# A change to a kernel

A Trainium2 kernel in raw Bass. Each change is traced through the code before it is run; then its result is given, and at the end why.

## The inputs

From the reference program:

~~~python
kernel_name = 'mk_flamingo_gated_d1_seqx_r4_4e4fe0'
~~~

The reference program's inputs, by name, type and shape:

~~~text
x: float32 [2, 1024, 256]
ctx_768: float32 [2, 64, 192]
g_xattn: float32 [1]
g_ffn: float32 [1]
L0_xattn_g_x: float32 [256]
L0_xattn_b_x: float32 [256]
L0_xattn_g_c: float32 [192]
L0_xattn_b_c: float32 [192]
L0_xattn_Wq: float32 [256, 1024]
L0_xattn_Wk: float32 [192, 1024]
L0_xattn_Wv: float32 [192, 1024]
L0_xattn_Wo: float32 [1024, 256]
L0_ffn_router_w: float32 [256, 8]
L0_ffn_router_b: float32 [8]
L0_ffn_w1: float32 [8, 256, 512]
L0_ffn_b1: float32 [8, 512]
L0_ffn_w2: float32 [8, 512, 256]
L0_ffn_b2: float32 [8, 256]
L0_ffn_sw1: float32 [2, 256, 512]
L0_ffn_sb1: float32 [2, 512]
L0_ffn_sw2: float32 [2, 512, 256]
L0_ffn_sb2: float32 [2, 256]
~~~

## The kernel

This version passes the check below. Parts that the changes do not touch are left out, as marked.

~~~python
import numpy as np
import concourse.bass as bass
from concourse import mybir
from contextlib import ExitStack
F32 = mybir.dt.float32
F32R = mybir.dt.float32r
I32 = mybir.dt.int32
U32 = mybir.dt.uint32
ALU = mybir.AluOpType
ACT = mybir.ActivationFunctionType
AX = mybir.AxisListType
P = 128
BATCH, SEQ, D = 2, 1024, 256
TOK = BATCH * SEQ
NT = TOK // P
TPB = SEQ // P
KD = D // P
H, DH, CTX, CDIM = 16, 64, 64, 192
NPAIR = H // 2
HJ = H * CTX
KC, CK = 2, CDIM // 2
E, S, HID = 8, 2, 512
# ... lines 23 to 32 left out
TPS = SUB // P
# ... lines 34 to 36 left out
BANK = 512
INNER = H * DH
# ... lines 39 to 45 stand in the diff
GROUP_OUT = 4
NAME_TILES = (E - 1) * NT + SLOT_TILES
NAME = 3
IN_FLIGHT = 4
BACK = 4
# ... lines 51 to 53 left out
def build(nc, x, ctx, g_xattn, g_ffn, g_x, b_x, g_c, b_c, Wq, Wk, Wv, Wo,
          router_w, router_b, w1, b1, w2, b2, sw1, sb1, sw2, sb2, out):
    st = ExitStack()
    with st:
        def sb(name, shape, dt=F32):
            return st.enter_context(nc.sbuf_tensor(name, shape, dt))
        def sem(name):
            return st.enter_context(nc.semaphore(name))
        psum = st.enter_context(nc.psum_tensor("psum", [P, 8 * BANK], F32))
        bank = [psum[:, i * BANK:(i + 1) * BANK] for i in range(8)]
# ... lines 64 to 67 left out
        HT_WORDS, W_WORDS, SW_WORDS = SHC * SUB, E * HC * D, S * KD * HID
        AT_X = 0
        AT_COLS = AT_X + NT * D
        AT_Y = AT_COLS + 2 * KD * SUB
        AT_YT = AT_Y + 2 * KC * INNER
        AT_W = AT_YT + KD * TOK
        AT_SW = AT_W + 2 * W_WORDS
# ... lines 75 to 86 left out
        xs_all = at_words("xs_all", [P, NT, D], AT_X)
# ... lines 88 to 90 left out
        A_WORDS = BATCH * KD * HJ
        A = split("A", [P, BATCH, KD, HJ], AT_W, AT_W + A_WORDS)
        VW = split("VW", [P, BATCH, NPAIR, D], AT_W + 2 * A_WORDS, AT_W + 3 * A_WORDS)
        w1_raw = at_words("w1_raw", [P, E, KD, HID], AT_W)
        w1_s = split("w1", [P, E, KD, HID], AT_W + W_WORDS, AT_W)
# ... lines 96 to 103 left out
        wv_sb = at_words("wv_sb", [P, KC, INNER], AT_Y + KC * INNER)
        wq_sb = at_words("wq_sb", [P, KD, INNER], AT_YT)
        wo_sb = at_words("wo_sb", [P, NPAIR, D], AT_YT + KD * INNER)
        b2_split = at_words("b2_split", [COPIES * GAP, D], AT_Y, F32R)
        def row_of(word, specs):
            got = []
            for name, shape, dt in specs:
                got.append(at_words(name, shape, word, dt))
# ... lines 112 to 120 stand in the diff
            ("zbuf", [P, 2, D], F32), ("xn_raw", [P, 2, KD, P], F32), ("xn_hi", [P, 2, KD, P], F32R),
            ("xn_lo", [P, 2, KD, P], F32R), ("pt_hi", [P, NPAIR, P], F32R), ("pt_lo", [P, NPAIR, P], F32R),
            ("ybuf", [P, 2, D], F32), ("yTb", [P, 2, KD, P], F32), ("vbd", [P, NPAIR, BATCH, P], F32)])
# ... lines 124 to 126 left out
        (vec_rows, cvec_rows, b2_rows, st1, ones, before, iota_e_i, iota_tile_i, iota_slot_i,
         iota_e, iota_tile, iota_slot, oh, chosen, run_a0, run_a1, run_b0, run_b1, run_e0, run_e1, full_tile, tiles_e,  tot, place, picked, pos_f, passed,
         emap_f, first_row, unused, two_u, ends_s, moved, moved_f, val, idx, prob, dif, ex, den, mv1, ve1, ra, rq, rb, r1, mx, sm, rinv, lg, v8, i8), end = row_of(scratch, [
# ... lines 130 to 148 left out
        assert AT_W2 <= scratch and end <= END, (scratch, end, END)
# ... lines 150 to 157 left out
        late = shared_buffers("late", AT_W + W_WORDS, AT_W + W_WORDS + 2 * KD * SUB)
        final = shared_buffers("final", AT_W + W_WORDS + SUB_WORDS, AT_W2)
        y_got = [at_words(f"y_got{i}", [P, NT, D], AT_W + i * NT * D) for i in range(2)]
        assert 2 * NT * D <= W_WORDS and SUB_WORDS + 2 * KD * SUB <= W_WORDS
        assert 4 * SUB + 2 * HT_WORDS <= W_WORDS
        (hs, hr, xsl, xsT_hi, xsT_lo, ysl, hr_hi, hr_lo, xsT2_lo), end = row_of(AT_STEP, [
            ("hs", [P, HID], F32), ("hr", [P, HC, P], F32), ("xsl", [P, 2, D], F32),
            ("xsT_hi", [P, KD, P], F32R), ("xsT_lo", [P, KD, P], F32R), ("ysl", [P, 2, D], F32),
            ("hr_hi", [P, 2, HC, P], F32R), ("hr_lo", [P, 2, HC, P], F32R), ("xsT2_lo", [P, KD, 2 * P], F32R)])
# ... lines 167 to 177 left out
        assert end <= AT_W2
# ... lines 179 to 204 left out
        bias_w = sb("bias_w", [P, 2, SUB], F32R)
        ld_ctx, ld_cvec, ld_v, ld_o, ld_small, ld_gate, ld_b2, rows_moved = (
# ... lines 207 to 215 stand in the diff
                             "b2_ready"))
        cmv_ready, cve_ready, crc_ready, cn_ready, cnt_psum, cnt_ready = (
            sem(n) for n in ("cmv_ready", "cve_ready", "crc_ready", "cn_ready", "cnt_psum", "cnt_ready"))
        kv_zeroed, cvec_psum, cvec_ready, vec_psum, vec_ready, kv_psum, kv_ready, wqt_psum, wqt_ready = (
            sem(n) for n in ("kv_zeroed", "cvec_psum", "cvec_ready", "vec_psum", "vec_ready", "kv_psum", "kv_ready",
                             "wqt_psum", "wqt_ready"))
        wqt_act = sem("wqt_act")
        fold_psum, fold_hi, fold_lo, vw_psum, vw_hi, vw_lo = (
            sem(n) for n in ("fold_psum", "fold_hi", "fold_lo", "vw_psum", "vw_hi", "vw_lo"))
        st1_ready, mv1_ready, r1_step, r1_ready, tg_ready, htg_ready = (
            sem(n) for n in ("st1_ready", "mv1_ready", "r1_step", "r1_ready", "tg_ready", "htg_ready"))
        z_ready, zt_psum, xn_raw_ready, xn_hi_ready, xn_ready, s_psum, max_ready, sub_ready, exp_ready = (
            sem(n) for n in ("z_ready", "zt_psum", "xn_raw_ready", "xn_hi_ready", "xn_ready", "s_psum", "max_ready",
                             "sub_ready", "exp_ready"))
        half_ready, sum_ready, rcp_ready, p_ready, pt_psum, pt_hi_ready, pt_lo_ready, o_psum = (
            sem(n) for n in ("half_ready", "sum_ready", "rcp_ready", "p_ready", "pt_psum", "pt_hi_ready", "pt_lo_ready",
                             "o_psum"))
        x1_ready, st2_ready, mv2_ready, ve2_ready, r2_ready, y_ready = (
            sem(n) for n in ("x1_ready", "st2_ready", "mv2_ready", "ve2_ready", "r2_ready", "y_ready"))
        y_kept = [sem(f"y_kept{i}") for i in range(2)]
        yt_psum, yt_ready, l_psum, l_ready, val_ready, idx_ready, top_kept = (
            sem(n) for n in ("yt_psum", "yt_ready", "l_psum", "l_ready", "val_ready", "idx_ready", "top_kept"))
        sw_hi_ready, sw_ready, w1_hi_ready, w1_ready, w2_hi_ready, w2_ready = (
            sem(n) for n in ("sw_hi_ready", "sw_ready", "w1_hi_ready", "w1_ready", "w2_hi_ready", "w2_ready"))
        tables_ready, rank_read, runs_ready = sem("tables_ready"), sem("rank_read"), sem("runs_ready")
        route, chosen_ready, count_psum, dif_ready, ex_ready, pos_ready, routed_all = (
            sem(n) for n in ("route", "chosen_ready", "count_psum", "dif_ready", "ex_ready", "pos_ready", "routed_all"))
        first_pair_used = sem("first_pair_used")
        cols_hi, cols_ready, comb_step, cur_ready, sh_psum, sh_raw, sh_hi, sh_lo, acc_psum, acc_free = (
            sem(n) for n in ("cols_hi", "cols_ready", "comb_step", "cur_ready", "sh_psum", "sh_raw",
                             "sh_hi", "sh_lo", "acc_psum", "acc_free"))
        names_ready, weights_kept, scattered = sem("names_ready"), sem("weights_kept"), sem("scattered")
        pair_summed, summed = sem("pair_summed"), sem("summed")
        table_loaded = [sem(f"table_loaded{i}") for i in range(IN_FLIGHT)]
        got = [sem(f"got{i}") for i in range(NT // GROUP_OUT)]
        xsl_loaded = [sem(f"xsl_loaded{i}") for i in range(2)]
        xsl2_loaded = [sem(f"xsl2_loaded{i}") for i in range(2)]
        half_used, sw_moved = (sem(n) for n in ("half_used", "sw_moved"))
        w1_moved = sem("w1_moved")
        xt_psum, xt_hi, xt_lo, b1_ready, h_psum, h_ready, ht_psum, ht_raw, ht_hi, ht_lo, ye_psum, ye_ready = (
            sem(n) for n in ("xt_psum", "xt_hi", "xt_lo", "b1_ready", "h_psum", "h_ready", "ht_psum", "ht_raw", "ht_hi",
                             "ht_lo", "ye_psum", "ye_ready"))
        y_stored = [sem(f"y_stored{i}") for i in range(2)]
        bias_psum = sem("bias_psum")
        out_ready, out_stored = sem("out_ready"), sem("out_stored")
        x_rows = x.rearrange("b (t p) d -> p (b t) d", p=P)
# ... lines 262 to 270 left out
        STEPS = range(-LEAD, NT + 3)
        LOOP0, LOOP1 = LEAD, NT - LEAD
# ... lines 273 to 287 stand in the diff
                    before[i]()
                step(i, i % 2, lambda t: 0 <= t < NT, i)
            with eng.Fori(0, (LOOP1 - LOOP0) // TOGETHER) as j:
                for u in range(TOGETHER):
                    step(LOOP0 + u + j * TOGETHER, u % 2, lambda t: True, None, u == 0)
            for i in range(LOOP1, STEPS.stop):
                if i in before:
                    before[i]()
                step(i, i % 2, lambda t: 0 <= t < NT, i)
        SW_PIECES = LOOP1 - LOOP0
        SW_PIECE = 2 * SW_WORDS // SW_PIECES
# ... lines 299 to 324 left out
        def routed(eng, step, double, before={}):
            for s in range(DOUBLE0):
                if s in before:
                    before[s]()
                step(s, s % 2)
# ... lines 330 to 335 left out
            for s in range(SINGLE1, SLOT_TILES):
                step(s, s % 2)
# ... lines 338 to 342 left out
        def group(g):
            return slice(g * GROUP_OUT, (g + 1) * GROUP_OUT)
# ... lines 345 to 347 left out
        def _(sp):
            sp.dma_start(ctx_sb[:, :], ctx.rearrange("b j c -> (b j) c")).then_inc(ld_ctx, 16)
            sp.dma_start(cvec_rows[KC:2 * KC, :], b_c.rearrange("(k p) -> k p", p=CK)).then_inc(ld_cvec, 16)
# ... lines 351 to 364 stand in the diff
            sp.dma_start(sw_raw[:, SW_WORDS:].rearrange("p (m n) -> p m n", m=SHC),
                         sw2.rearrange("s (m p) n -> p (s m) n", p=P)).then_inc(ld_sw, 16)
# ... lines 367 to 387 left out
            for t in range(NT - 4):
                keep_y(t)
                if t == LEAD:
# ... lines 391 to 403 left out
            for s in range(SLOT_TILES):
# ... lines 405 to 412 left out
                if n >= 0:
                    for i in range(2):
# ... lines 415 to 418 left out
                        piece = slice((2 * n + i) * SW_WORDS // BACK, (2 * n + i + 1) * SW_WORDS // BACK)
                        sp.dma_start(sw_s[1][:, piece].bitcast(F32), sw_lo_kept[:, piece]).then_inc(sw_moved, 16)
# ... lines 421 to 426 left out
            def store_late(c):
                for t in range(c * TPS, (c + 1) * TPS):
                    sp.wait_ge(out_ready, t - EARLY * TPS + 1)
                    sp.dma_start(out_rows[:, t, :], xs_all[:, t, :]).then_inc(out_stored, 16)
            for n, g in enumerate(GROUPS_OUT[1:]):
                sp.wait_ge(summed, n + 2)
                sp.dma_start(out_rows[:, group(g), :], xs_all[:, group(g), :]).then_inc(out_stored, 16)
# ... lines 434 to 438 left out
        def _(pool):
# ... lines 440 to 442 left out
            pool.wait_ge(consts_a, 3)
            nc.gpsimd.affine_select(out=ident[:, :], in_=ones[:, :], compare_op=ALU.is_equal, fill=0.0, base=0,
# ... lines 445 to 451 stand in the diff
            nc.gpsimd.tensor_tensor(rc[:, :], vec[:, :], minus_half[:, 0:1], ALU.pow).then_inc(crc_ready, 1)
            nc.gpsimd.iota(iota_e_i[:, :], [[1, E]], base=0, channel_multiplier=0).then_inc(counters, 1)
# ... lines 454 to 467 left out
            def twice_first(n_group):
                first, end = GROUPS[n_group]
                g, n = slice(first, end), n_group * 6
                pool.wait_ge(mv1_ready, end)
                nc.gpsimd.tensor_scalar(ve1[:, g], mv1[:, g, 1], EPS, None, ALU.add).then_inc(r1_step, 1)
                pool.wait_ge(r1_step, n + 1)
                nc.gpsimd.tensor_tensor(ra[:, g], ve1[:, g], minus_half[:, g], ALU.pow).then_inc(r1_step, 1)
                pool.wait_ge(r1_step, n + 2)
                nc.gpsimd.tensor_tensor(rq[:, g], ra[:, g], ra[:, g], ALU.mult).then_inc(r1_step, 1)
            def twice_last(n_group):
                first, end = GROUPS[n_group]
                g, n = slice(first, end), n_group * 6
                pool.wait_ge(r1_step, n + 3)
                nc.gpsimd.tensor_tensor(rq[:, g], rq[:, g], mv1[:, g, 1], ALU.mult).then_inc(r1_step, 1)
                pool.wait_ge(r1_step, n + 4)
                nc.gpsimd.tensor_scalar(rq[:, g], rq[:, g], EPS, None, ALU.add).then_inc(r1_step, 1)
                pool.wait_ge(r1_step, n + 5)
                nc.gpsimd.tensor_tensor(rb[:, g], rq[:, g], minus_half[:, g], ALU.pow).then_inc(r1_step, 1)
                pool.wait_ge(r1_step, n + 6)
                nc.gpsimd.tensor_tensor(r1[:, g], ra[:, g], rb[:, g], ALU.mult).then_inc(r1_ready, 1)
            def twice(n_group):
                twice_first(n_group)
                twice_last(n_group)
            def beside_last():
# ... lines 492 to 497 stand in the diff
                    if has(i - 1):
# ... lines 499 to 503 left out
                def halves():
                    if has(i + 1):
# ... lines 506 to 508 left out
                        nc.gpsimd.tensor_tensor(half_sum[:, :, :], Eb[q][:, :, 0:CTX // 2], Eb[q][:, :, CTX // 2:], ALU.add
# ... lines 510 to 516 left out
                def normalise():
                    if has(i + 1):
                        pool.wait_ge(rcp_ready, i + 2)
                        for g in range(2):
                            heads = slice(g * H // 2, (g + 1) * H // 2)
                            nc.gpsimd.tensor_tensor(Eb[q][:, heads, :], Eb[q][:, heads, :],
                                                    rinv[:, q, heads].unsqueeze(2).broadcast_to([P, H // 2, CTX]), ALU.mult
                                                    ).then_inc(p_ready, 1)
                def split_columns():
                    if has(i + 3):
                        pool.wait_ge(xn_hi_ready, i + 4)
                        nc.gpsimd.tensor_tensor(xn_lo[:, q, :, :], xn_raw[:, q, :, :], xn_hi[:, q, :, :].bitcast(F32),
                                                ALU.subtract).then_inc(xn_ready, 1)
                if fixed == 0:
                    split_columns()
                    normalise()
                else:
# ... lines 534 to 542 stand in the diff
                    nc.gpsimd.tensor_tensor(sw_s[1][:, piece], sw_raw[:, piece], sw_s[0][:, piece].bitcast(F32),
                                            ALU.subtract).then_inc(sw_ready, 1)
            cols_h, cols_l = early[0]
            def columns_rest(c):
                pool.wait_ge(cols_hi, c + 1)
                nc.gpsimd.tensor_tensor(cols_l[:, :, :, :], yT[:, c * TPS:(c + 1) * TPS, :, :],
                                        cols_h[:, :, :, :].bitcast(F32), ALU.subtract).then_inc(cols_ready, 1)
            turns = [(n, k, t) for n in range(len(RANKED)) for k in range(TOPK) for t in range(NT)[RANKED[n]]]
            def name(first, end):
                for n, k, t in turns[first:end]:
                    pool.wait_ge(pos_ready, n * TOPK + k + 1)
                    if (n, k, t) == turns[0]:
                        pool.wait_ge(names_filled, 16)
                        pool.wait_ge(names_ready, 2 * TOPK)
# ... lines 557 to 563 stand in the diff
                name(n, n + NAMED_PACE)
            def gather(s):
# ... lines 566 to 623 left out
        def _(act):
# ... lines 625 to 633 left out
            nc.scalar.activation(cvec_col[:, :], bank[CVEC_BANK][0:CK, 0:NCVEC], ACT.Copy).then_inc(cvec_ready, 1)
            act.wait_ge(cvec_ready, 1)
            act.wait_ge(cnt_psum, 1)
            nc.scalar.activation(cnT[0:CK, 0, :], bank[CN_BANKS[0]][0:CK, 0:P], ACT.Identity,
                                 bias=bc_col[:, 0:1], scale=gc_col[:, 0:1]).then_inc(cnt_ready, 1)
            def blocks(dst, n, src, scale):
                act.wait_ge(kv_psum, n + 1)
                g = n % 2
                src = src[:, :].rearrange("p (c b j) -> p c b j", c=NPAIR // 2, b=BATCH)
                for a in range(2):
# ... lines 644 to 652 stand in the diff
                                     bank[WQ_BANK + n].rearrange("p (c k n) -> p c k n", c=2, k=KD), ACT.Copy
                                     ).then_inc(wqt_act, 1)
# ... lines 655 to 669 stand in the diff
                for n in pieces:
                    b, c = VW_ORDER[n]
                    act.wait_ge(vw_psum, n + 1)
                    nc.scalar.activation(VW[0][:, b, c:c + 2, :],
                                         bank[VW_BANKS[n]].rearrange("p (c n) -> p c n", c=2),
                                         ACT.Copy).then_inc(vw_hi, 1)
# ... lines 676 to 678 left out
            def step(i, par, has, fixed, turn=False):
# ... lines 680 to 686 left out
                if has(i):
                    if fixed is None or i >= 1:
                        act.wait_ge(o_psum, i)
                    for g in range(2):
                        act.wait_ge(pt_psum, i * 2 + (g + 1))
                        last = nc.scalar.activation(pt_hi[:, g * 4:(g + 1) * 4, :],
                                                    bank[6 + g][:, :].rearrange("p (c n) -> p c n", c=4), ACT.Copy)
# ... lines 694 to 701 left out
                if has(i + 3):
# ... lines 703 to 705 left out
                    for k in range(KD):
                        last = nc.scalar.activation(xn_raw[:, q, k, :], bank[0][:, k * P:(k + 1) * P], ACT.Identity,
                                                    bias=bx_col[:, k:k + 1], scale=gx_col[:, k:k + 1])
                    last.then_inc(xn_raw_ready, 1)
                    act.wait_ge(xn_raw_ready, i + 4)
                    nc.scalar.activation(xn_hi[:, q, :, :], xn_raw[:, q, :, :], ACT.Copy).then_inc(xn_hi_ready, 1)
# ... lines 712 to 727 left out
                if fixed is None:
                    act.wait_ge(ld_sw, 32)
                    piece = bass.ds((i - LOOP0) * SW_PIECE, SW_PIECE)
                    nc.scalar.activation(sw_s[0][:, piece], sw_raw[:, piece], ACT.Copy).then_inc(sw_hi_ready, 1)
            def columns(c, buffers):
                nc.scalar.activation(buffers[0][0][:, :, :, :], yT[:, bass.ds(c * TPS, TPS), :, :], ACT.Copy
                                     ).then_inc(cols_hi, 1)
            def w1_copy(e):
                if e == 0:
                    act.wait_ge(ld_w1, 16)
                nc.scalar.activation(w1_s[0][:, e, :, :], w1_raw[:, e, :, :], ACT.Copy).then_inc(w1_hi_ready, 1)
            W2_FREE = {1: 0, 2: 0, 3: 0, 4: 0, 5: 2, 6: 4, 7: 6, 0: 6}
            def w2_copy(e):
# ... lines 741 to 744 left out
                nc.scalar.activation(w2_s[0][:, e, :, :], w2_raw[:, e, :, :], ACT.Copy).then_inc(w2_hi_ready, 1)
# ... lines 746 to 751 left out
            def activations_kept(c, j, buffers):
                _, stage, (hT_h, _) = buffers
                act.wait_ge(sh_raw, c * PAIRS + (j + 1))
                nc.scalar.activation(hT_h[:, 2 * j:2 * j + 2, :], stage[:, j % 2, :, :], ACT.Copy).then_inc(sh_hi, 1)
            def shared(c, buffers, pairs=range(PAIRS), copies=(), ahead=None):
                for j in pairs:
# ... lines 758 to 767 left out
                        due = copies if j == PAIRS - 1 else ()
                    else:
# ... lines 770 to 778 stand in the diff
                warm_gelu()
                act.wait_ge(sh_psum, 1)
# ... lines 781 to 786 left out
                first_columns()
            def first_columns():
# ... lines 789 to 795 stand in the diff
            act.wait_ge(yt_ready, NT)
            columns(1, early)
# ... lines 798 to 805 left out
            def turned(s, par):
                act.wait_ge(xt_psum, s + 1)
                nc.scalar.activation(xsT_hi[:, :, :], bank[par][:, 0:D].rearrange("p (k n) -> p k n", k=KD), ACT.Copy
                                     ).then_inc(xt_hi, 1)
            def output(s, par):
# ... lines 811 to 813 left out
                nc.scalar.activation(ysl[:, par, :], bank[6 + par][:, 0:D], ACT.Identity,
                                     scale=table[:, at(s), 2:3].rearrange("p a c -> p (a c)")).then_inc(ye_ready, 1)
            def turned_wide(s, par):
                act.wait_ge(xt_psum, s + 2)
                nc.scalar.activation(xsT2_hi[:, :, :], bank[par][:, 0:2 * D].rearrange("p (k n) -> p k n", k=KD), ACT.Copy
                                     ).then_inc(xt_hi, 2)
            def step(s, par):
# ... lines 821 to 844 left out
                nc.scalar.activation(hr_hi[:, par, :, :], hr[:, :, :], ACT.Copy).then_inc(ht_hi, 1)
            def double(d, par, s, j):
# ... lines 847 to 853 left out
                def kept(h):
# ... lines 855 to 861 left out
                    nc.scalar.activation(hr2_hi[:, 2 * h:2 * h + 2, :], hr2[:, :, :], ACT.Copy).then_inc(ht_hi, 1)
# ... lines 863 to 878 left out
            routed(act, step, double)
# ... lines 880 to 885 left out
        def _(pe):
# ... lines 887 to 891 left out
            def context():
# ... lines 893 to 897 left out
                for k in range(KC):
                    nc.tensor.transpose(bank[CN_BANKS[k]][0:CK, 0:P], cn[:, k * CK:(k + 1) * CK], ident[:, :]
                                        ).then_inc(cnt_psum, 1)
            def heads(w, g, out):
                for u in range(4):
                    c = g * 4 + u
                    for k in range(KC):
                        last = nc.tensor.matmul(out[:, u * P:(u + 1) * P], w[0:CK, k, c * P:(c + 1) * P],
                                                cnT[0:CK, k, :], start=(k == 0), stop=(k == KC - 1))
                last.then_inc(kv_psum, 1)
# ... lines 908 to 910 left out
            for g in range(2):
                pe.wait_ge(ld_k[g], 16)
                heads(wk_sb, g, bank[K_BANKS[g]])
            for n in range(4):
                if n % (4 // NQ) == 0:
                    pe.wait_ge(ld_q[n // (4 // NQ)], 16)
                for u in range(4):
                    c, k = n * 2 + u // 2, u % 2
                    last = nc.tensor.transpose(bank[WQ_BANK + n][:, u * P:(u + 1) * P], wq_sb[:, k, c * P:(c + 1) * P],
                                               ident[:, :])
# ... lines 921 to 957 stand in the diff
                        last = nc.tensor.matmul(bank[VW_BANKS[n]][:, u * D:(u + 1) * D],
                                                vbd[:, c0 + u, b, :], wo_sb[:, c0 + u, :], start=True, stop=True)
                    last.then_inc(vw_psum, 1)
                pe.wait_ge(vw_lo, VW_BANKS.index(0) + 1)
                pe.wait_ge(ld_b2, (2 + 2 * COPIES) * 16)
            def step(i, par, has, fixed, turn=False):
                q = 1 - par
                def weights():
                    if has(i):
                        for c in range(NPAIR):
                            if c == 0 and fixed == 0:
                                pe.wait_ge(vw_lo, VW_BANKS.index(7) + 1)
                            if c % 4 == 0:
                                pe.wait_ge(p_ready, i * 2 + (c // 4 + 1))
                            if c == NPAIR // 2 and (fixed is None or i >= 2):
# ... lines 973 to 986 left out
                        last.then_inc(zt_psum, 1)
                def scores_ahead(halves=range(2)):
# ... lines 989 to 995 stand in the diff
                            if fixed == 0:
# ... lines 997 to 1002 stand in the diff
                                    last = nc.tensor.matmul(bank[2 + 2 * par + g][:, :], x_part[:, par, k, :],
# ... lines 1004 to 1038 left out
                def output(parts, start, stop):
                    b = i // TPB
                    n = 0
                    for p_part, v_part in parts:
                        for c in range(NPAIR):
# ... lines 1044 to 1092 left out
            def projection(buffers, acc):
                _, _, (hT_h, hT_l) = buffers
                def products(j, h_part, w_parts, start=False, stop=False, tiles=range(TPS)):
                    for t in tiles:
# ... lines 1097 to 1111 left out
            def project(c, buffers, with_bias=True, with_later=False, acc=ACC, bias=None, ahead=None):
# ... lines 1113 to 1116 left out
                for j in range(PAIRS):
# ... lines 1118 to 1125 left out
                    if j >= 1:
                        pe.wait_ge(sh_lo, c * PAIRS + j)
# ... lines 1128 to 1136 stand in the diff
                group = chosen[:, RANKED[n], :].rearrange("p t e -> p (t e)")
                nc.tensor.matmul(ahead, before[:, :], group, start=True, stop=True)
# ... lines 1139 to 1148 left out
            def project_first(j, tiles):
                pe.wait_ge(sh_hi, j + 1)
                products(j, hT_h, sw2_s, start=(j == 0), tiles=tiles)
            def project_first_rest(j, tiles):
# ... lines 1153 to 1159 stand in the diff
                project_first(j, range(TPS))
                project_first_rest(j - 2, range(1, TPS) if j == 2 else range(TPS))
# ... lines 1162 to 1194 left out
            def turn_wide(rows, loaded, times, s, par):
# ... lines 1196 to 1244 left out
            def step(s, par):
# ... lines 1246 to 1282 left out
            def double(d, par, s, j):
# ... lines 1284 to 1289 left out
                for m in range(HC):
                    n, half = 0, m // 2
# ... lines 1292 to 1321 left out
            routed(pe, step, double)
# ... lines 1323 to 1333 left out
        def _(dve):
# ... lines 1335 to 1337 left out
            nc.vector.bn_stats(stc[:, :], ctx_sb[:, :]).then_inc(cmv_ready, 1)
# ... lines 1339 to 1341 left out
            nc.vector.tensor_scalar(cn[:, :], ctx_sb[:, :], mvc[:, 0:1], rc[:, 0:1], ALU.subtract, ALU.mult
                                    ).then_inc(cn_ready, 1)
            TABLES = 11
            def rank_tables():
# ... lines 1346 to 1349 left out
                nc.vector.tensor_scalar(cnT[0:CK, 1, :], bank[CN_BANKS[1]][0:CK, 0:P], gc_col[:, 1:2], bc_col[:, 1:2],
# ... lines 1351 to 1358 left out
                dve.wait_ge(tables_ready, TABLES - 1)
                nc.vector.tensor_scalar(first_row[:, :], iota_e[:, :], float(TOK), None, ALU.mult).then_inc(tables_ready, 1)
# ... lines 1361 to 1391 stand in the diff
                    dve.wait_ge(vw_psum, n + 1)
                    dve.wait_ge(vw_hi, n + 1)
                    nc.vector.tensor_tensor(VW[1][:, b, c:c + 2, :], bank[VW_BANKS[n]].rearrange("p (c n) -> p c n", c=2),
                                            VW[0][:, b, c:c + 2, :].bitcast(F32), ALU.subtract).then_inc(vw_lo, 1)
            def small_things():
# ... lines 1397 to 1399 left out
                r = slice(2 * GAP, 3 * GAP)
                nc.vector.tensor_tensor(b2_split[r, :], b2_rows[r, :], b2_split[r, :].bitcast(F32), ALU.subtract
# ... lines 1402 to 1405 left out
            def step(i, par, has, fixed, turn=False):
                q = 1 - par
                scores = psum[:, (2 + 2 * par) * BANK:(4 + 2 * par) * BANK].rearrange("p (h j) -> p h j", h=H)
                def rows():
                    if has(i - 1):
# ... lines 1411 to 1414 left out
                        row = xs_all[:, at(i - 1), :].rearrange("p a d -> p (a d)")
                        nc.vector.tensor_scalar(ybuf[:, q, :], row, mv2[:, q, 0:1], r2[:, q:q + 1], ALU.subtract, ALU.mult
# ... lines 1417 to 1422 left out
                if has(i - 1):
                    dve.wait_ge(o_psum, i)
                    row = xs_all[:, at(i - 1), :].rearrange("p a d -> p (a d)")
                    nc.vector.scalar_tensor_tensor(row, bank[1][:, 0:D], tg[:, 0:1], row, ALU.mult, ALU.add
                                                   ).then_inc(x1_ready, 1)
                    alone()
# ... lines 1429 to 1436 stand in the diff
                        dve.wait_ge(zt_psum, i + 3)
                    t = i + 4
                    nc.vector.tensor_scalar(zbuf[:, par, :], xs_all[:, at(t), :].rearrange("p a d -> p (a d)"),
# ... lines 1440 to 1447 stand in the diff
                    nc.vector.bn_aggr(mv2[:, q, :], st2[:, q, :]).then_inc(mv2_ready, 1)
                if fixed == NT - 1:
                    rank(0)
                    position(0, 0)
                if has(i):
                    dve.wait_ge(pt_psum, i * 2 + 2)
                    dve.wait_ge(pt_hi_ready, i + 1)
                    nc.vector.tensor_tensor(pt_lo[:, :, :], psum[:, 6 * BANK:8 * BANK].rearrange("p (c n) -> p c n", c=NPAIR),
                                            pt_hi[:, :, :].bitcast(F32), ALU.subtract).then_inc(pt_lo_ready, 1)
                if turn or fixed in ROWS_FIRST:
                    rows()
# ... lines 1459 to 1473 left out
                if not turn and fixed not in ROWS_FIRST:
                    rows()
# ... lines 1476 to 1485 left out
                if has(i + 2):
# ... lines 1487 to 1489 left out
                    nc.vector.tensor_tensor(Eb[par][:, :, :], scores, mx[:, par, :].unsqueeze(2).broadcast_to([P, H, CTX]),
                                            ALU.subtract).then_inc(sub_ready, 1)
                if has(i - 2):
# ... lines 1493 to 1499 stand in the diff
                count[0] += 1
                ins.then_inc(route, 1)
                dve.wait_ge(route, count[0])
            def columns_rest(c, buffers):
                cols_h, cols_l = buffers[0]
                dve.wait_ge(cols_hi, c + 1)
                nc.vector.tensor_tensor(cols_l[:, :, :, :], yT[:, bass.ds(c * TPS, TPS), :, :],
                                        cols_h[:, :, :, :].bitcast(F32), ALU.subtract).then_inc(cols_ready, 1)
            def hidden_rest(c, j, buffers):
                _, stage, (hT_h, hT_l) = buffers
                dve.wait_ge(sh_hi, c * PAIRS + (j + 1))
                pair = slice(2 * j, 2 * j + 2)
                nc.vector.tensor_tensor(hT_l[:, pair, :], stage[:, j % 2, :, :], hT_h[:, pair, :].bitcast(F32),
                                        ALU.subtract).then_inc(sh_lo, 1)
            def choose(n):
# ... lines 1515 to 1518 left out
                nc.vector.tensor_tensor(dif[:, g], val[:, g, 1], val[:, g, 0], ALU.subtract).then_inc(dif_ready, 1)
# ... lines 1520 to 1533 left out
            def read_counts(n, ahead, totals):
# ... lines 1535 to 1537 left out
                link(nc.vector.tensor_tensor(tot[:, g, :], totals,
                                             first_row[:, :].unsqueeze(1).broadcast_to([P, RANK_TILES, E]), ALU.subtract))
                nc.vector.tensor_copy(run_t[n][0][:, PADT:, :], totals).then_inc(runs_ready, 1)
                nc.vector.tensor_tensor(place[:, g, :], ahead, tot[:, g, :], ALU.subtract).then_inc(rank_read, 1)
# ... lines 1542 to 1569 left out
            def bias_weights(c, *later):
                tiles = [comb[:, bass.ds(b * TPS, TPS), :] for b in (c, *later)]
# ... lines 1572 to 1662 left out
            def w2_rest(e):
                dve.wait_ge(w2_hi_ready, W2_SPLIT.index(e) + 1)
                nc.vector.tensor_tensor(w2_s[1][:, e, :, :], w2_raw[:, e, :, :], w2_s[0][:, e, :, :].bitcast(F32),
                                        ALU.subtract).then_inc(w2_ready, 1)
            def w1_rest(e):
                dve.wait_ge(w1_hi_ready, e + 1)
                nc.vector.tensor_tensor(w1_s[1][:, e, :, :], w1_raw[:, e, :, :], w1_s[0][:, e, :, :].bitcast(F32),
                                        ALU.subtract).then_inc(w1_ready, 1)
# ... lines 1671 to 1693 left out
            def turned(s, par):
                dve.wait_ge(xt_hi, s + 1)
                nc.vector.tensor_tensor(xsT_lo[:, :, :], bank[par][:, 0:D].rearrange("p (k n) -> p k n", k=KD),
                                        xsT_hi[:, :, :].bitcast(F32), ALU.subtract).then_inc(xt_lo, 1)
# ... lines 1698 to 1701 left out
            def turned_wide(s, par):
                dve.wait_ge(xt_hi, s + 2)
                nc.vector.tensor_tensor(xsT2_lo[:, :, :], bank[par][:, 0:2 * D].rearrange("p (k n) -> p k n", k=KD),
                                        xsT2_hi[:, :, :].bitcast(F32), ALU.subtract).then_inc(xt_lo, 2)
# ... lines 1706 to 1717 left out
            def step(s, par):
# ... lines 1719 to 1742 left out
            def double(d, par, s, j):
                def half_left(h):
                    dve.wait_ge(ht_hi, s + (h + 1))
                    nc.vector.tensor_tensor(hr2_lo[:, 2 * h:2 * h + 2, :], hr2[:, :, :], hr2_hi[:, 2 * h:2 * h + 2, :].bitcast(F32),
                                            ALU.subtract).then_inc(ht_lo, 1)
# ... lines 1748 to 1787 left out
            def add_last(c, acc):
                for t in range(TPS):
                    dve.wait_ge(acc_psum, c * TPS + (t + 1))
                    nc.vector.scalar_tensor_tensor(xs_all[:, c * TPS + t, :], bank[acc + t][:, 0:D], half_tg[:, 0:1],
                                                   xs_all[:, c * TPS + t, :], ALU.mult, ALU.add).then_inc(out_ready, 1)
# ... lines 1793 to 1819 left out
~~~

## The check

Each version is built for the chip and then run in the instruction-level simulator with its race detector on. The run must end, and the outputs must be finite and agree with the reference within bounds. A version can fail by a data race, a semaphore race, a deadlock, NaN or inf, wrong values, a read of memory that it has not written, or a refusal by the build. The simulator fills memory that was never written with NaN and refuses most reads of bytes that still belong to an earlier tile.

## Change 1, to the kernel above

~~~diff
--- before.py
+++ after.py
@@ -39,7 +39,8 @@
 EPS = 1e-5
 SCALE = 1.0 / np.sqrt(DH)
 BIAS_ROWS = E + S
-GROUPS = ((0, 4), (4, 8), (8, NT))
+GROUPS = ((0, 2), (2, 4), (4, 8), (8, NT))
+X_PIECES = ((0, 2), (2, 4), (4, 8), (8, 12), (12, NT))
 RANK_TILES = NT // 2
 RANKED = (slice(0, RANK_TILES), slice(RANK_TILES, NT))
 LEAD = 4
@@ -112,9 +113,9 @@
                 word += int(np.prod(shape[1:]))
                 word = -(-word // 8) * 8
             return got, word
-        (ctx_sb, cn, cnT, kbd, wqT), end = row_of(AT_W + 2 * A_WORDS, [
+        (ctx_sb, cn, cnT, kT, wqT), end = row_of(AT_W + 2 * A_WORDS, [
             ("ctx_sb", [P, CDIM], F32), ("cn", [P, CDIM], F32), ("cnT", [P, KC, P], F32),
-            ("kbd", [P, NPAIR, BATCH, P], F32), ("wqT", [P, NPAIR, KD, P], F32)])
+            ("kT", [P, NPAIR, BATCH * CTX], F32), ("wqT", [P, NPAIR, KD, P], F32)])
         assert end <= AT_W + 4 * A_WORDS
         (Eb0, Eb1, half_sum, zbuf, xn_raw, xn_hi, xn_lo, pt_hi, pt_lo, ybuf, yTb, vbd), scratch = row_of(AT_STEP, [
             ("Eb0", [P, H, CTX], F32), ("Eb1", [P, H, CTX], F32), ("half_sum", [P, H, CTX // 2], F32),
@@ -207,9 +208,9 @@
             sem(n) for n in ("ld_ctx", "ld_cvec", "ld_v", "ld_o", "ld_small", "ld_gate", "ld_b2", "rows_moved"))
         NK = 2
         ld_k = [sem(f"ld_k{i}") for i in range(NK)]
-        NX, NQ = 4, 2
+        NQ = 2
         ld_q = [sem(f"ld_q{i}") for i in range(NQ)]
-        ld_x = [sem(f"ld_x{i}") for i in range(NX)]
+        ld_x = [sem(f"ld_x{i}") for i in range(len(X_PIECES))]
         ld_sw, ld_w1, ld_w2 = (sem(n) for n in ("ld_sw", "ld_w1", "ld_w2"))
         consts, consts_a, counters, zeros_ready, names_filled, rows_zeroed, b2_hi, b2_ready = (
             sem(n) for n in ("consts", "consts_a", "counters", "zeros_ready", "names_filled", "rows_zeroed", "b2_hi",
@@ -273,15 +274,19 @@
         ROWS_FIRST = (NT - 2, NT - 1, NT)
         TOGETHER = 4
         WQ_BANK, K_BANKS, VEC_BANK = 1, (5, 6), 7
-        WQ_DVE, WQ_ACT = (0, 1), (2, 3)
+        WQ_DVE, WQ_ACT = (0, 2), (1, 3)
         CVEC_BANK, CN_BANKS = 2, (0, 3)
         WARM, WARM_CVEC, WARM_MORE = 8, 4, 5
-        FOLD_BANK, FOLDS = 1, 8
-        FOLD_HALVES = (range(0, FOLDS // 2), range(FOLDS // 2, FOLDS))
-        V_BANKS = (6, 7)
+        FOLD_BANKS = (5, 6, 1, 2, 3, 4, 5, 6)
+        FOLDS = len(FOLD_BANKS)
+        V_BANKS = (7, 1)
         VW_BANKS = (4, 5, 0, 1, 6, 7, 2, 3)
         VW_AHEAD, VW_FIRST = 2, 4
         VW_ORDER = ((0, 0), (0, 2), (1, 0), (1, 2), (0, 4), (0, 6), (1, 4), (1, 6))
+        def fold_part(part, n):
+            half, k, a = n // 4, n // 2 % 2, n % 2
+            return part[:, :, k, :].rearrange("p b (c a j) -> p b c a j", a=2, j=CTX
+                                              )[:, :, half * 4:half * 4 + 4, a, :].rearrange("p b c j -> p c b j")
         def attention(eng, step, before={}):
             for i in range(STEPS.start, LOOP0):
                 if i in before:
@@ -351,14 +356,16 @@
             for i in range(NK):
                 piece = slice(i * INNER // NK, (i + 1) * INNER // NK)
                 sp.dma_start(wk_sb[0:CK, :, piece], Wk[:, piece].rearrange("(k p) n -> p k n", p=CK)).then_inc(ld_k[i], 16)
+            def load_x(i):
+                tiles = slice(*X_PIECES[i])
+                sp.dma_start(xs_all[:, tiles, :], x_rows[:, tiles, :]).then_inc(ld_x[i], 16)
             for i in range(NQ):
                 piece = slice(i * INNER // NQ, (i + 1) * INNER // NQ)
                 sp.dma_start(wq_sb[:, :, piece], Wq[:, piece].rearrange("(k p) n -> p k n", p=P)).then_inc(ld_q[i], 16)
-            n = NT // NX
-            sp.dma_start(xs_all[:, 0:n, :], x_rows[:, 0:n, :]).then_inc(ld_x[0], 16)
+                load_x(i)
             sp.dma_start(wv_sb[0:CK], Wv.rearrange("(k p) n -> p k n", p=CK)).then_inc(ld_v, 16)
-            for i in range(1, NX):
-                sp.dma_start(xs_all[:, i * n:(i + 1) * n, :], x_rows[:, i * n:(i + 1) * n, :]).then_inc(ld_x[i], 16)
+            for i in range(NQ, len(X_PIECES)):
+                load_x(i)
             sp.dma_start(wo_sb[:, :, :], Wo.rearrange("(c p) n -> p c n", p=P)).then_inc(ld_o, 16)
             sp.dma_start(sw_raw[:, 0:SW_WORDS].rearrange("p (s k n) -> p s k n", s=S, k=KD),
                          sw1.rearrange("s (k p) n -> p s k n", p=P)).then_inc(ld_sw, 16)
@@ -445,7 +452,6 @@
                                     pattern=[[-1, P]], channel_multiplier=1).then_inc(consts, 1)
             nc.gpsimd.affine_select(out=before[:, :], in_=ones[:, :], compare_op=ALU.is_gt, fill=0.0, base=0,
                                     pattern=[[1, P]], channel_multiplier=-1).then_inc(consts, 1)
-            nc.gpsimd.memset(kbd[:, :, :, :], 0.0).then_inc(kv_zeroed, 1)
             pool.wait_ge(cmv_ready, 2)
             nc.gpsimd.tensor_scalar(vec[:, :], mvc[:, 1:2], EPS, None, ALU.add).then_inc(cve_ready, 1)
             pool.wait_ge(cve_ready, 1)
@@ -492,6 +498,7 @@
                 columns_rest(0)
             nc.gpsimd.memset(vbd[:, :, :, :], 0.0).then_inc(kv_zeroed, 1)
             twice(0)
+            twice(1)
             def step(i, par, has, fixed, turn=False):
                 q = 1 - par
                 def scale_rows():
@@ -534,9 +541,9 @@
                     normalise()
                     split_columns()
                 if fixed == -2:
-                    twice_first(2)
+                    twice_first(3)
                 if fixed == -1:
-                    twice_last(2)
+                    twice_last(3)
                 if fixed is None:
                     piece = bass.ds((i - LOOP0) * SW_PIECE, SW_PIECE)
                     pool.wait_ge(sw_hi_ready, i - (LOOP0 - 1))
@@ -557,7 +564,7 @@
                     pool.wait_ge(weights_kept, n + 1)
                     nc.gpsimd.indirect_dma_start(names, bass.IndirectOffsetOnAxis(ap=pos[:, k, t:t + 1], axis=0),
                                                  named[:, k, t, :], None).then_inc(scattered, 16)
-            attention(pool, step, {-2: lambda: twice(1), NT - 3: beside_last})
+            attention(pool, step, {-2: lambda: twice(2), NT - 3: beside_last})
             name(0, NAMED_FIRST)
             for n in range(NAMED_FIRST, len(turns), NAMED_PACE):
                 pool.wait_ge(sh_hi, NAMED_FROM + (n - NAMED_FIRST) // NAMED_PACE)
@@ -644,9 +651,10 @@
                     rows = slice(a * DH, (a + 1) * DH)
                     nc.scalar.activation(dst[rows, g * 4:(g + 1) * 4, :, a * CTX:(a + 1) * CTX], src[rows],
                                          ACT.Copy, scale=float(scale)).then_inc(kv_ready, 1)
-            act.wait_ge(kv_zeroed, 1)
-            for n in range(2):
-                blocks(kbd, n, bank[K_BANKS[n]], SCALE)
+            for g in range(2):
+                act.wait_ge(kv_psum, g + 1)
+                nc.scalar.activation(kT[:, g * 4:(g + 1) * 4, :], bank[K_BANKS[g]].rearrange("p (c n) -> p c n", c=4),
+                                     ACT.Copy, scale=float(SCALE)).then_inc(kv_ready, 1)
             for n in WQ_ACT:
                 act.wait_ge(wqt_psum, n + 1)
                 nc.scalar.activation(wqT[:, n * 2:(n + 1) * 2, :, :],
@@ -655,15 +663,14 @@
             act.wait_ge(vec_psum, 1)
             nc.scalar.activation(vec_col[:, :], bank[VEC_BANK][:, 0:NVEC], ACT.Copy).then_inc(vec_ready, 1)
             act.wait_ge(vec_ready, 1)
-            def fold_out(half):
-                for n in FOLD_HALVES[half]:
-                    act.wait_ge(fold_psum, n + 1)
-                    k, c = n // 4, (n % 4) * 2
-                    nc.scalar.activation(A[0][:, :, k, c * P:(c + 2) * P].rearrange("p b (c n) -> p c b n", c=2),
-                                         bank[FOLD_BANK + n % 4].rearrange("p (c b n) -> p c b n", c=2, b=BATCH), ACT.Copy
-                                         ).then_inc(fold_hi, 1)
+            def fold_out(banks):
+                for n in banks:
+                    act.wait_ge(fold_psum, n // 2 + 1)
+                    nc.scalar.activation(fold_part(A[0], n), bank[FOLD_BANKS[n]].rearrange("p (c b j) -> p c b j", c=4, b=BATCH),
+                                         ACT.Copy).then_inc(fold_hi, 1)
             def values_blocks():
-                act.wait_ge(kv_zeroed, 2)
+                fold_out(range(FOLDS - 2, FOLDS))
+                act.wait_ge(kv_zeroed, 1)
                 for n in range(2):
                     blocks(vbd, 2 + n, bank[V_BANKS[n]], 1.0)
             def values_out(pieces):
@@ -770,9 +777,8 @@
                         due = copies[2:] if j == PAIRS - 1 else copies[j:j + 1] if j < 2 else ()
                     for copy in due:
                         copy()
-            def fold_all_out():
-                fold_out(0)
-                fold_out(1)
+            def fold_most_out():
+                fold_out(range(FOLDS - 2))
             def warm_gelu():
                 nc.scalar.activation(warm[:, :], minus_half[:, 0:1], ACT.Gelu)
             def first_pair():
@@ -789,7 +795,7 @@
                 act.wait_ge(yt_ready, TPS)
                 act.wait_ge(names_filled, 16)
                 columns(0, early)
-            attention(act, step, {-3: fold_all_out, -2: values_blocks,
+            attention(act, step, {-3: fold_most_out, -2: values_blocks,
                                   NT - 3: exponent_and_columns, NT - 1: first_pair,
                                   NT: lambda: shared(0, early, range(1, 2)),
                                   NT + 1: lambda: shared(0, early, range(2, PAIRS))})
@@ -921,37 +927,40 @@
                 last.then_inc(wqt_psum, 1)
             pe.wait_ge(ld_small, 64)
             nc.tensor.transpose(bank[VEC_BANK][:, 0:NVEC], vec_rows[:, :], ident[0:NVEC, 0:NVEC]).then_inc(vec_psum, 1)
-            def fold(half):
-                for n in FOLD_HALVES[half]:
-                    if n in WQ_DVE:
-                        pe.wait_ge(wqt_ready, WQ_DVE.index(n) + 1)
-                    if n in WQ_ACT:
-                        pe.wait_ge(wqt_act, WQ_ACT.index(n) + 1)
+            def fold():
+                for n in range(FOLDS // 2):
+                    half, k = n // 2, n % 2
                     if n == 0:
                         pe.wait_ge(kv_ready, 2)
-                    if n == 2:
-                        pe.wait_ge(kv_ready, 4)
-                    if n >= 4:
-                        pe.wait_ge(fold_lo, n - 3)
-                    for u in range(2):
-                        k, c = n // 4, (n % 4) * 2 + u
-                        last = nc.tensor.matmul(bank[FOLD_BANK + n % 4][:, u * 2 * P:(u + 1) * 2 * P], wqT[:, c, k, :],
-                                                kbd[:, c, :, :], start=True, stop=True)
+                    if FOLD_BANKS[2 * n] in FOLD_BANKS[:2 * n]:
+                        pe.wait_ge(fold_lo, FOLD_BANKS.index(FOLD_BANKS[2 * n]) + 2)
+                    for u in range(4):
+                        if k == 0 and u == 0:
+                            pe.wait_ge(wqt_ready, half + 1)
+                        if k == 0 and u == 2:
+                            pe.wait_ge(wqt_act, half + 1)
+                        for a in range(2):
+                            rows = slice(a * DH, (a + 1) * DH)
+                            last = nc.tensor.matmul(bank[FOLD_BANKS[2 * n + a]][:, u * P:(u + 1) * P],
+                                                    wqT[rows, half * 4 + u, k, :], kT[rows, half * 4 + u, :],
+                                                    start=True, stop=True)
                     last.then_inc(fold_psum, 1)
-            def value_heads():
-                pe.wait_ge(ld_v, 16)
-                pe.wait_ge(vec_ready, 1)
-                for g in range(2):
-                    heads(wv_sb, g, bank[V_BANKS[g]])
+            def value_heads(g):
+                if g == 0:
+                    pe.wait_ge(ld_v, 16)
+                    pe.wait_ge(vec_ready, 1)
+                else:
+                    pe.wait_ge(fold_lo, FOLD_BANKS.index(V_BANKS[g]) + 1)
+                heads(wv_sb, g, bank[V_BANKS[g]])
             def values():
                 pe.wait_ge(ld_o, 16)
                 for n, (b, c0) in enumerate(VW_ORDER):
                     if n == 0:
-                        pe.wait_ge(kv_ready, 6)
+                        pe.wait_ge(kv_ready, 4)
                     if VW_BANKS[n] == 0:
                         pe.wait_ge(xn_raw_ready, 2)
-                    if n == 4:
-                        pe.wait_ge(kv_ready, 8)
+                    if n == VW_BANKS.index(V_BANKS[1]):
+                        pe.wait_ge(kv_ready, 6)
                     if VW_BANKS[n] == 2:
                         pe.wait_ge(sub_ready, 1)
                     for u in range(2):
@@ -989,7 +998,7 @@
                     if has(i + 2):
                         if 0 in halves:
                             if fixed == -2:
-                                pe.wait_ge(fold_lo, FOLDS)
+                                pe.wait_ge(fold_lo, FOLDS // 2)
                             pe.wait_ge(xn_ready, i + 3)
                             if fixed is None or i >= 0:
                                 pe.wait_ge(sub_ready, i + 1)
@@ -997,6 +1006,9 @@
                                 pe.wait_ge(vw_lo, 8)
                         b = (i + 2) // TPB
                         for g in halves:
+                            if fixed == -2 and g == 1:
+                                value_heads(1)
+                                pe.wait_ge(fold_lo, FOLDS)
                             n = 0
                             for x_part, a_part in ((xn_hi, A[0]), (xn_hi, A[1]), (xn_lo, A[0])):
                                 for k in range(KD):
@@ -1128,9 +1140,6 @@
                         products(j - 1, hT_l, sw2_s[0:1])
                 pe.wait_ge(sh_lo, c * PAIRS + PAIRS)
                 products(PAIRS - 1, hT_l, sw2_s[0:1], stop=True)
-            def fold_all():
-                fold(0)
-                fold(1)
             COUNTS = RANK_TILES * E
             def count_choices(n, ahead, totals):
                 pe.wait_ge(chosen_ready, n + 1)
@@ -1153,7 +1162,7 @@
                 pe.wait_ge(sh_lo, j + 1)
                 products(j, hT_l, sw2_s[0:1], tiles=tiles)
             products, hT_h, hT_l, _ = projection(early, ACC)
-            attention(pe, step, {-3: fold_all, -2: value_heads, -1: values})
+            attention(pe, step, {-3: fold, -2: lambda: value_heads(0), -1: values})
             for j in range(2):
                 project_first(j, range(1, TPS))
             for j in range(2, PAIRS):
@@ -1361,31 +1370,32 @@
             rank_tables()
             def statistics(first, end):
                 for t in range(first, end):
-                    if t % (NT // NX) == 0:
-                        dve.wait_ge(ld_x[t // (NT // NX)], 16)
+                    for i, piece in enumerate(X_PIECES):
+                        if t == piece[0]:
+                            dve.wait_ge(ld_x[i], 16)
                     nc.vector.bn_stats(st1[:, t, :], xs_all[:, t, :]).then_inc(st1_ready, 1)
             def moments(first, end):
                 for t in range(first, end):
                     dve.wait_ge(st1_ready, t + 1)
                     nc.vector.bn_aggr(mv1[:, t, :], st1[:, t, :]).then_inc(mv1_ready, 1)
+            statistics(*GROUPS[0])
+            moments(*GROUPS[0])
             for n in WQ_DVE:
                 dve.wait_ge(wqt_psum, n + 1)
                 src = bank[WQ_BANK + n].rearrange("p (c k n) -> p c k n", c=2, k=KD)
                 nc.vector.tensor_copy(wqT[:, n * 2:(n + 1) * 2, :, :], src).then_inc(wqt_ready, 1)
-            statistics(*GROUPS[0])
-            moments(*GROUPS[0])
-            def fold_rest(half):
-                for n in FOLD_HALVES[half]:
-                    dve.wait_ge(fold_psum, n + 1)
+            statistics(*GROUPS[1])
+            moments(*GROUPS[1])
+            def fold_rest(banks):
+                for n in banks:
+                    dve.wait_ge(fold_psum, n // 2 + 1)
                     dve.wait_ge(fold_hi, n + 1)
-                    k, c = n // 4, (n % 4) * 2
-                    part = [a[:, :, k, c * P:(c + 2) * P].rearrange("p b (c n) -> p c b n", c=2) for a in A]
-                    nc.vector.tensor_tensor(part[1], bank[FOLD_BANK + n % 4].rearrange("p (c b n) -> p c b n", c=2, b=BATCH),
-                                            part[0].bitcast(F32), ALU.subtract).then_inc(fold_lo, 1)
+                    nc.vector.tensor_tensor(fold_part(A[1], n), bank[FOLD_BANKS[n]].rearrange("p (c b j) -> p c b j", c=4, b=BATCH),
+                                            fold_part(A[0], n).bitcast(F32), ALU.subtract).then_inc(fold_lo, 1)
             def fold_and_statistics():
-                fold_rest(1)
-                statistics(*GROUPS[1])
-                moments(*GROUPS[1])
+                fold_rest(range(2, FOLDS))
+                statistics(*GROUPS[2])
+                moments(*GROUPS[2])
             def values_rest(pieces):
                 for n in pieces:
                     b, c = VW_ORDER[n]
@@ -1429,8 +1439,10 @@
                     dve.wait_ge(x1_ready, i)
                     nc.vector.bn_stats(st2[:, q, :], row).then_inc(st2_ready, 1)
                 if has(i + 4):
-                    if fixed == 0:
+                    if fixed == GROUPS[1][0] - LEAD:
                         dve.wait_ge(r1_ready, 2)
+                    if fixed == GROUPS[2][0] - LEAD:
+                        dve.wait_ge(r1_ready, 3)
                     if fixed == LOOP0 - 1:
                         dve.wait_ge(r1_ready, len(GROUPS))
                     if fixed is None or i >= -2:
@@ -1440,8 +1452,8 @@
                                             mv1[:, at(t), 0:1].rearrange("p a d -> p (a d)"), r1[:, at(t)],
                                             ALU.subtract, ALU.mult).then_inc(z_ready, 1)
                 if fixed == -2:
-                    statistics(*GROUPS[2])
-                    moments(*GROUPS[2])
+                    statistics(*GROUPS[3])
+                    moments(*GROUPS[3])
                 if has(i - 1):
                     alone()
                     dve.wait_ge(st2_ready, i)
@@ -1493,7 +1505,7 @@
                     alone()
                     dve.wait_ge(val_ready, i - 1)
                     nc.vector.max_index(i8[:, par, :], v8[:, par, :], lg[:, par, :]).then_inc(idx_ready, 1)
-            fold_rest(0)
+            fold_rest(range(0, 2))
             dve.wait_ge(r1_ready, 1)
             count = [0]
             def link(ins):
~~~

### Trace

1. Hunks in order.
- Constants: `GROUPS` gets four entries; `X_PIECES` cuts the x load into five.
- `kbd` (`[P, NPAIR, BATCH, P]`) becomes `kT` (`[P, NPAIR, BATCH * CTX]`).
- `ld_x` gets five semaphores.
- `WQ_DVE, WQ_ACT = (0, 2), (1, 3)`; `FOLD_BANKS = (5, 6, 1, 2, 3, 4, 5, 6)`; `V_BANKS = (7, 1)`; new `fold_part`.
- SP: `load_x` interleaved with the Wq loads.
- Pool: the kbd memset and its `kv_zeroed` increment go; `twice(1)` moves up; the last group is 3; `before` holds `twice(2)`.
- ACT: whole-bank `kT` copies; `fold_out` per bank; `values_blocks` drains folds 6 and 7 first and waits for `kv_zeroed` 1.
- PE: `fold` uses 64-row matmuls; `value_heads(g)` is split; new waits in `values` and `scores_ahead`.
- DVE: statistics reordered, `fold_rest` by bank, new `r1_ready` waits.

2. x loading and statistics. Pieces are (0,2),(2,4),(4,8),(8,12),(12,16), and `statistics` waits for `ld_x[i]` where `t == piece[0]`. Group 3 covers 8 to 15 and waits at 8 and at 12. DVE crosses the pieces in order, so every tile read follows its load's full 16.

3. `r1` by group. Could DVE read `r1` of a tile too early? At i=-4, t=0, after `r1_ready` 1. At i=-2, t=2 needs group 1: `GROUPS[1][0] - LEAD` = -2, wait 2. At i=0, t=4: wait 3. At i=3 it waits for 4, and t=8 comes at i=4. Pool's r1_step bases of 0, 6, 12 and 18 match six increments per group. Pool's `twice(1)` needs `mv1_ready` 4, which DVE supplies before `fold_rest(range(0, 2))`. These agree.

4. `kT` space and contents. kbd held 8*2*128 = 2048 words per partition; kT holds 1024, so the row shrinks. `heads` puts 4 chunks of 128 columns in a bank, and the copy `"p (c n) -> p c n", c=4` writes `kT[:, g*4:(g+1)*4, :]` in full. No zero fill is needed, because each matmul takes only the 64 rows of one head. Total `kv_ready` is now 2 (kT), then 4 and 6 from the two vbd blocks. `values` waits for 4 at n=0 and 6 at n=3; heads 4 and up begin at n=4. The single remaining memset gives `kv_zeroed` 1, as waited.

5. Operands of the new matmul. `wqT[rows, ...]` and `kT[rows, ...]` start together at partition 0 or 64, with K=64. The output is 128 columns on 128 partitions. Row tiles a=0 and a=1 may run side by side, and the Trainium skill's PSUM page forbids two row tiles in one bank at once. The pairs are (5,6), (1,2), (3,4), (5,6), always a=0 in the first and a=1 in the second, so no bank is shared. `last` is the final matmul in issue order, and the skill's TensorE page says matmuls complete in program order, so `fold_psum` covers both banks.

6. `fold` at n=0: half 0, k 0, banks 5 and 6. These are `K_BANKS`, read by the kT copies; `pe.wait_ge(kv_ready, 2)` orders that. u=0 waits for `wqt_ready` 1 (piece 0, heads 0 and 1); u=2 waits for `wqt_act` 1 (piece 1, heads 2 and 3). At n=1 the banks are 1 and 2, which held Wq pieces 0 and 1; both were read before those two waits passed. This trip is ordered.

7. `fold` at n=2: half 1, k 0, banks `FOLD_BANKS[4]` = 3 and `FOLD_BANKS[5]` = 4. The bank-reuse test asks whether 3 is in (5, 6, 1, 2); it is not, so there is no `fold_lo` wait. At u=0 the only wait is `wqt_ready` 2, DVE's copy of piece 2 out of bank 3. Then a=0 writes bank 3 columns 0 to 127, and a=1 writes bank 4 columns 0 to 127 at once.
What did bank 4 hold? `bank[WQ_BANK + n]` with n=3 is bank 4: the transposed Wq piece 3. ACT reads it in `for n in WQ_ACT` on the second trip, incrementing `wqt_act` to 2. PE waits for `wqt_act` 2 only at `if k == 0 and u == 2`, after u=0 and u=1 have overwritten columns 0 to 255 of bank 4.

8. Does anything else order ACT's read of bank 4 before that write? PE has so far seen `kv_ready` 2 and `wqt_act` 1, both from ACT instructions ahead of the piece 3 copy. `wqt_ready` 2 comes from DVE, whose copies wait for `wqt_psum` and, before that, the statistics loads; no printed DVE line there waits for `wqt_act`. `fold` runs before step -3. In step -4, DVE's z for tile 0 comes only after `fold_rest(range(0, 2))`, so PE cannot be waiting on it; lines 1004 to 1038 are left out, but `has(i + 2)` is false there. In the previous `fold`, n=3 (bank 4) waited for `WQ_ACT.index(3) + 1` before its first write. The edge has gone. TensorE write against ScalarE read in one bank, same columns, without order: this is a data race, and if the accesses overlap it is also a bank collision.

9. Remaining fold trips. n=3 uses banks 5 and 6: `FOLD_BANKS.index(5) + 2` = 2, so DVE has finished parts 0 and 1. `fold_rest` waits for `fold_hi` n+1, so ACT's reads come first too. That reuse is closed.

10. Value heads. Bank 7 waits for `vec_ready`, ACT's read of it. Bank 1 waits for `fold_lo` index(1)+1 = 3, part 2, which is bank 1. Could this deadlock? ACT's `values_blocks` drains 6 and 7, then block 3 needs `kv_psum` 4 from PE inside step -2 at g=1. PE there needs `xn_ready` 1 and `fold_lo` 4, made by steps already passed on ACT and Pool and by DVE's fold rest; `fold_lo` 8 follows ACT's drain of 6 and 7. No cycle appears in the printed lines.

11. Scores at i=-2: g=0 writes bank 2 after `fold_lo` 4 (part 3 held bank 2) and reads heads 0 to 7, made by parts 0 to 3. g=1 writes bank 3 after `fold_lo` 8. `fold_part` maps part n to half n//4, k n//2%2, a n%2, the same as the PE loop's 2n+a. Values and order agree here.

12. Weighing. The one fault found is the bank 4 write at n=2, u=0, a=1, ahead of the `wqt_act` 2 wait. It is missing on every schedule as an ordering edge, even where the ACT copy would usually finish first by time, since PE has a dozen matmuls between. A detector that looks at ordering should report it; finite, correct values remain possible only if it looks at overlap alone. The forecast is a data race between ACT's copy of Wq piece 3 and the fold matmul.

Verdict before the run: it fails with a data race (chance of passing: 13 in 100).

### Result

The version failed with a data race.

~~~text
PsumBankConflict: PSUM bank conflict (core 0): PE WRITE(psum) and the earlier Activation READ(psum) both use PSUM bank 4, partitions 0-31, and nothing orders them: the earlier instruction is Activation instruction #12 and engine PE is only synchronized with Activation instructions through #11.
Prior Instruction I-1495 : ACT Activation wait:S[wqt_psum]>=4 out=[dt.float32@wqT_75_set+1536:[[2048, 128], [1, 512]]] in=[dt.float32@psum_set+2048:[[4096, 128], [1, 512]], 0, 1, 0] func=ActivationFunctionType.Copy  update:S[wqt_act]++1
Current Instruction I-2650 :  PE Matmult out=[dt.float32@psum_set+2048:[[4096, 128], [1, 128]]] in=[dt.float32@kT_74_set+66048:[[1024, 64], [1, 128]], dt.float32@wqT_75_set+132096:[[2048, 64], [1, 128]]] start_tensor_calc=True stop_tensor_calc=True tile_size=(64, 128) tile_position=(64, 0) 
~~~

## Trying a fix

Step 7 found this fault. PE I-2650 is the n=2, u=0, a=1 fold matmul at `tile_position=(64, 0)`. ACT I-1495 (#12) is the piece 3 copy out of bank 4, which raises `wqt_act` to 2. PE knows ACT only through #11. The wait for 2 must precede half 1's first matmul.

~~~diff
--- before.py
+++ after.py
@@ -938,5 +938,5 @@
                         if k == 0 and u == 0:
                             pe.wait_ge(wqt_ready, half + 1)
-                        if k == 0 and u == 2:
+                        if k == 0 and u == 2 - 2 * half:
                             pe.wait_ge(wqt_act, half + 1)
                         for a in range(2):
~~~

For half 1 both Wq waits now come at u=0, before banks 3 and 4 are written; half 0 keeps its wait at u=2. ACT copies piece 3 after `wqt_psum` 4, which PE raises before `fold`, so the wait cannot close a cycle. Banks 1, 2, 5 and 6 already have their edges. The remaining risk is a fault that this stop hid in the split value heads or in left-out lines of the steps, which seems the smaller likelihood. Chance of passing: 83 in 100.

The patched version passed the check.

The run confirms that the wait closes the fault; the patched version was not run on a chip. The patch cures it by restoring the missing edge. "The wait for 2 must precede half 1's first matmul" is too strong: that matmul, a=0, writes bank 3. A wait just before the a=1 matmul at n=2, u=0 would do. The patch gives up the overlap of that one a=0 matmul with ACT's copy.

## Why change 1 failed

The skill's PSUM page has the rule: a TensorE write and a ScalarE read of one bank and quadrant must be ordered. Before the change, `fold` waited for a Wq piece's copy at the head of the trip that first wrote that piece's bank, so one wait guarded both the data and the bank. On a chip an overlap would raise `PSUM_COLLISION`, and a late read would take fold sums for Wq; how often that would happen was not measured.

The trace in hindsight. Steps 7 and 8 decided it, and they hold: bank 4, the second ACT copy, and the wait placed at u=2.

Step 8's dismissal of step -4 leaned in part on left-out lines, though the message confirms the gap.

The pass of the patched version settles, for the simulator, step 10's doubt about a cycle and steps 9 and 11 on bank reuse and scores; step 5's point on row tiles rests on the bank pairs in `FOLD_BANKS`.

Steps 4 and 6 are false in one label: the index they call heads counts chunks of 128 columns, which are pairs of heads. Piece 0 of Wq is pairs 0 and 1 (heads 0 to 3), piece 1 is pairs 2 and 3 (heads 4 to 7), and n=4 of `VW_ORDER` begins pair 4 (head 8). The ordering argued there does not change.

To carry over. When accumulator banks are renumbered, list for every new bank the last accesses that other engines make to it, and check that a wait or a chain of waits orders each of them before the first new write to the bank, not merely before the first use of the data that a reader copied out.
